# A change to a kernel

A Trainium2 kernel in Tile for eight cores. Each change is traced through the code before it is run; then its result is given, and at the end why.

## The inputs

From the reference program:

~~~python
kernel_name = 'mk_decoder_postln_d1_seqx_r8_56c187'
~~~

The reference program's inputs, by name, type and shape, before any split over the cores:

~~~text
x: bfloat16 [16, 128, 128]
ctx_1024: bfloat16 [16, 128, 128]
L0_attn_W_Q: bfloat16 [16, 64, 128]
L0_attn_b_Q: bfloat16 [16, 64]
L0_attn_W_K: bfloat16 [16, 64, 128]
L0_attn_b_K: bfloat16 [16, 64]
L0_attn_W_V: bfloat16 [16, 64, 128]
L0_attn_b_V: bfloat16 [16, 64]
L0_attn_W_O: bfloat16 [16, 128, 64]
L0_attn_b_O: bfloat16 [128]
L0_xattn_Wq: bfloat16 [1024, 128]
L0_xattn_bq: bfloat16 [1024]
L0_xattn_Wk: bfloat16 [1024, 128]
L0_xattn_bk: bfloat16 [1024]
L0_xattn_Wv: bfloat16 [1024, 128]
L0_xattn_bv: bfloat16 [1024]
L0_xattn_Wo: bfloat16 [128, 1024]
L0_xattn_bo: bfloat16 [128]
L0_ffn_routing_token: bfloat16 [128]
L0_ffn_light_gamma: bfloat16 [128]
L0_ffn_light_w1: bfloat16 [128, 64]
L0_ffn_light_b1: bfloat16 [64]
L0_ffn_light_w2: bfloat16 [64, 128]
L0_ffn_light_b2: bfloat16 [128]
L0_ffn_heavy_gamma: bfloat16 [128]
L0_ffn_heavy_w1: bfloat16 [128, 512]
L0_ffn_heavy_b1: bfloat16 [512]
L0_ffn_heavy_w2: bfloat16 [512, 128]
L0_ffn_heavy_b2: bfloat16 [128]
~~~

## The kernel

This version passes the check below.

~~~python
from concourse import mybir, bass
from concourse.masks import make_identity
BF = mybir.dt.bfloat16
F32 = mybir.dt.float32
I32 = mybir.dt.int32
ACT = mybir.ActivationFunctionType
ALU = mybir.AluOpType
AX = mybir.AxisListType
NB = 2
BIG = 1.0e30
SHIFT = 40.0
LO, HI = 1.0e-30, 1.0e30
CH = ((0, 1, 4, 5), (2, 3, 6, 7))
ORDER = (
    "Qp1 Qp0 Kp1 Ke1 Qe1 RTp Kp0 Qe0 Sp01 CXp CXe Vp0 RTe Ke0 Sp00 Se01 Ve0 WOp Vp1 Se00 Ap01 Ap00 WOe "
    "An01 An00 CSp Ve1 Sp11 XVp0 OTp0 CSe OTe0 Se11 Sp10 XKp1 Yr0 Se10 Ap10 XKe1 XVe0 Ap11 Yp0 An10 An11 "
    "Yst0 XKp0 OTp1 XQb0 OTe1 XVp1 XVd0 Ypow0 X10 XKe0 X1Tp0 Yr1 X1Te0 XSm01 XQp0 XVe1 XQe10 Yp1 XSm00 "
    "XKswap XQe00 XVd1 XSp01 GAp Yst1 Ypow1 XSp00 X11 XQb1 XSe01 GAe X1Tp1 XAp01 X1Te1 XSe00 GAv XQp1 "
    "XSm11 XQe11 XAn01 XAp00 XQe01 XSm10 XAn00 XSp11 XSp10 XOTp0 XWp XSe11 XSe10 XAp11 XWe XOTe0 XAn11 "
    "XAp10 Hb1 XYr0 XYp0 XAn10 XOTp1 GAw XYst0 XOTe1 Hb0 XYr1 XYpow0 XN0 XYp1 XYst1 XYpow1 X20 NTp0 NTe0 "
    "XN1 Hp0 NTp1 X21 TL He0 FYr0 NTe1 Hp1 FLv FYp0 He1 FYr1 FYp1 FYst0 FYst1 FYpow0 Yo0 FLp FYpow1 Yo1 "
    "FLe"
).split()
def input_shard_spec():
    sh = (("core_a", "core_b", "hbm"), None, None)
    return {"x": sh, "ctx_1024": sh}
def kernel(tc, ins, outs):
    nc = tc.nc
    V, S, G, PE = nc.vector, nc.scalar, nc.gpsimd, nc.tensor
    out = outs[0][:, :, :]
    ins = {k: v[tuple([slice(None)] * len(v.shape))] for k, v in ins.items()}
    with tc.sbuf_pool(name="sb", bufs=1) as sb, tc.psum_pool(name="ps", bufs=1) as ps:
        def big(name, dt=F32, shape=(128, 1024)):
            return ps.tile(list(shape), dt, name=name, tag="big", bufs=3)
        def small(name, dt=F32, shape=(128, 512)):
            return ps.tile(list(shape), dt, name=name, tag="sm", bufs=2)
        def cp(eng, o, i):
            if eng is S:
                S.copy(o, i)
            else:
                V.tensor_copy(o, i)
        def tload(name, src, eng, shape=(128, 1024), part=None):
            t = sb.tile(list(shape), BF, name=name)
            eng.dma_start_transpose(out=t[:], in_=src)
            return t
        def load(name, shape, src, eng):
            t = sb.tile(shape, BF, name=name)
            eng.dma_start(out=t[:], in_=src)
            return t
        warm = sb.tile([128, 512], BF, name="warm")
        V.memset(warm[:], 0.0)
        ident = sb.tile([128, 128], BF, name="ident")
        R = sb.tile([128, 128], BF, name="R")
        R2 = sb.tile([128, 128], BF, name="R2")
        w1l = sb.tile([128, 128], BF, name="w1l")
        w2l = sb.tile([128, 128], BF, name="w2l")
        G.memset(R[:], 0.0)
        make_identity(nc, ident[:])
        G.memset(R2[:], 0.0)
        G.memset(w1l[:], 0.0)
        G.memset(w2l[:], 0.0)
        x_sb = load("x_sb", [128, NB, 128], ins["x"].rearrange("b s d -> s b d"), nc.scalar)
        wqT = tload("wqT", ins["L0_attn_W_Q"].rearrange("h k d -> (h k) d"), nc.sync)
        bqT = load("bqT", [128, 8], ins["L0_attn_b_Q"].rearrange("(c i) k -> (i k) c", i=2), nc.scalar)
        wkT = tload("wkT", ins["L0_attn_W_K"].rearrange("h k d -> (h k) d"), nc.sync)
        ctx_sb = load("ctx_sb", [128, NB, 128], ins["ctx_1024"].rearrange("b s d -> s b d"), nc.scalar)
        wvT = tload("wvT", ins["L0_attn_W_V"].rearrange("h k d -> (h k) d"), nc.sync)
        wc = sb.tile([128, 8, 2, 64], BF, name="wc")
        for i in range(2):
            nc.scalar.dma_start(out=wc[:, :, i, :], in_=ins["L0_attn_W_O"][8 * i:8 * i + 8].rearrange("c d k -> d c k"))
        xkwT = tload("xkwT", ins["L0_xattn_Wk"], nc.sync)
        xvwT = tload("xvwT", ins["L0_xattn_Wv"], nc.sync)
        bvb = load("bvb", [128, 1024], ins["L0_xattn_bv"].unsqueeze(0).to_broadcast([128, 1024]), nc.sync)
        xqwT = tload("xqwT", ins["L0_xattn_Wq"], nc.sync)
        xwo_n = load("xwo_n", [128, 1024], ins["L0_xattn_Wo"], nc.sync)
        w1h = load("w1h", [128, 512], ins["L0_ffn_heavy_w1"], nc.sync)
        w2h = load("w2h", [128, 4, 128], ins["L0_ffn_heavy_w2"].rearrange("(c p) d -> p c d", p=128), nc.sync)
        r_xbk, r_xbv, r_xbq, r_bv, r_fin = 0, 16, 32, 40, 48
        r_b1, r_gam = 4, 9
        def row(t, r0, n, src, eng, c1=128):
            eng.dma_start(out=t[r0:r0 + n, 0:c1], in_=src)
        def dup(src):
            return src.rearrange("(h k) -> h k", k=64).unsqueeze(1).to_broadcast([16, 2, 64])
        G.dma_start(out=R[r_bv:r_bv + 8, :].rearrange("c (i k) -> c i k", i=2),
                            in_=ins["L0_attn_b_V"].rearrange("(i c) k -> c i k", i=2))
        row(R, r_fin + 0, 1, ins["L0_attn_b_O"].unsqueeze(0), G)
        G.dma_start(out=R[r_xbk:r_xbk + 16, :].rearrange("h (i k) -> h i k", i=2), in_=dup(ins["L0_xattn_bk"]))
        row(R, r_xbq, 8, ins["L0_xattn_bq"].rearrange("(h k) -> h k", k=128), G)
        row(R, r_fin + 1, 1, ins["L0_xattn_bo"].unsqueeze(0), G)
        row(R2, r_gam + 0, 1, ins["L0_ffn_heavy_gamma"].unsqueeze(0), G)
        row(R2, r_gam + 1, 1, ins["L0_ffn_light_gamma"].unsqueeze(0), G)
        row(R2, r_b1, 4, ins["L0_ffn_heavy_b1"].rearrange("(c p) -> c p", p=128), G)
        row(R2, r_b1 + 4, 1, ins["L0_ffn_light_b1"].unsqueeze(0), G, 64)
        row(R2, 2, 1, ins["L0_ffn_heavy_b2"].unsqueeze(0), G)
        row(R2, 3, 1, ins["L0_ffn_light_b2"].unsqueeze(0), G)
        G.dma_start(out=w1l[:, 0:64], in_=ins["L0_ffn_light_w1"])
        G.dma_start(out=w2l[0:64, :], in_=ins["L0_ffn_light_w2"])
        nshift = sb.tile([128, 1], F32, name="nshift")
        V.memset(nshift[:], -SHIFT)
        mhalf = sb.tile([128, 2], F32, name="mhalf")
        G.memset(mhalf[:], -0.5)
        ones = sb.tile([128, 2], F32, name="ones")
        G.memset(ones[:], 1.0)
        v_sb = sb.tile([128, NB, 16, 66], BF, name="v_sb")
        xv = sb.tile([128, NB, 16, 66], BF, name="xv")
        G.memset(v_sb[:, :, :, 64:66], 1.0)
        G.memset(xv[:, :, :, 64:66], 1.0)
        scr = sb.tile([128, 2], F32, name="scr")
        S.activation(scr[:, 0:1], nshift[:], ACT.Exp)
        mr8 = sb.tile([128, 8], BF, name="mr8")
        V.tensor_scalar(mr8[:], ident[:, 0:8], 1.0, BIG, op0=ALU.subtract, op1=ALU.mult)
        mlt = sb.tile([128, 16, 8], BF, name="mlt")
        V.tensor_copy(mlt[:], ident[:, 0:8].unsqueeze(1).to_broadcast([128, 16, 8]))
        ml = mlt[:].rearrange("p g s -> p (g s)")
        mr = mr8[:].unsqueeze(1).to_broadcast([128, 64, 8])
        rc_all = sb.tile([128, 64], F32, name="rc_all")
        def warmup(n, p=None):
            p = p or small("warm_p")
            for _ in range(n):
                PE.matmul(p[:, 0:512], warm[:, 0:128], warm[:], start=True, stop=True)
        def mm(o, l, r, start=False):
            PE.matmul(o, l, r, start=start, stop=True, skip_group_check=True)
        def rowsel(r):
            return ident[:, r:r + 1].to_broadcast([128, 128])
        warmup(6)
        def transpose2(name, src):
            p = small(name + "_p", BF, (128, 256))
            o = sb.tile([128, 256], BF, name=name)
            for b in range(NB):
                PE.transpose(p[:, b * 128:(b + 1) * 128], src[:, b, :], ident[:])
            V.tensor_copy(o[:], p[:])
            return o
        xT = transpose2("xT", x_sb)
        warmup(2)
        qT = sb.tile([128, 8, 256], BF, name="qT")
        kT = sb.tile([128, 8, 256], BF, name="kT")
        RT = sb.tile([128, 128], BF, name="RT")
        cst = sb.tile([128, 128], BF, name="cst")
        woT = sb.tile([128, 8, 128], BF, name="woT")
        xwoT = sb.tile([128, 8, 128], BF, name="xwoT")
        ctxT = sb.tile([128, 256], BF, name="ctxT")
        xkA = sb.tile([128, 16, 16, 8], BF, name="xkA")
        xkB = sb.tile([128, 16, 16, 8], BF, name="xkB")
        x1 = sb.tile([128, NB, 128], BF, name="x1")
        x2 = sb.tile([128, NB, 128], BF, name="x2")
        xn = sb.tile([128, NB, 128], BF, name="xn")
        y = sb.tile([128, NB, 128], BF, name="y")
        every = sb.tile([128, 8, 256], BF, name="every")
        gam = sb.tile([128, 2], F32, name="gam")
        fl = sb.tile([1, 1], I32, name="fl")
        st = {}
        def tmp(name, shape, dt=BF, bufs=2):
            return sb.tile(shape, dt, name=name, tag=name, bufs=bufs)
        def once(key, name, shape):
            if key not in st:
                st[key] = tmp(name, shape)
            return st[key]
        def flat(t):
            return t.rearrange("p a b -> p (a b)")
        def transpose8(dst, srcs):
            for c in range(8):
                PE.transpose(dst[:, c * 128:(c + 1) * 128], srcs(c), ident[:])
        def Qp(g, wT=None):
            p = st["Q", g] = big("q_p")
            for j, c in enumerate(CH[g]):
                mm(p[:, j * 256:(j + 1) * 256], (wT or wqT)[:, c * 128:(c + 1) * 128], xT[:], start=(j % 2 == 0))
        def split(o, p, g):
            return (o[:].rearrange("p (x g y) t -> p g x y t", x=2, g=2)[:, g],
                    p[:].rearrange("p (x y t) -> p x y t", x=2, y=2))
        def Qe(g):
            dst, src = split(qT, st["Q", g], g)
            bias = bqT[:].rearrange("p (x g y) -> p g x y", x=2, g=2)[:, g]
            for x in range(2):
                V.tensor_tensor(dst[:, x], src[:, x], bias[:, x].unsqueeze(2).to_broadcast([128, 2, 256]), op=ALU.add)
        def Kp(g):
            p = st["K", g] = big("k_p")
            for j, c in enumerate(CH[g]):
                mm(p[:, j * 256:(j + 1) * 256], wkT[:, c * 128:(c + 1) * 128], xT[:], start=(j % 2 == 0))
        def Ke(g):
            dst, src = split(kT, st["K", g], g)
            for x in range(2):
                S.copy(dst[:, x], src[:, x])
        def Vp(b):
            p = st["V", b] = big("v_p")
            for j in range(2):
                mm(p[:, j * 512:(j + 1) * 512], xT[:, b * 128:(b + 1) * 128], wvT[:, j * 512:(j + 1) * 512], start=True)
        def Ve(b):
            cp((V, S)[b], v_sb[:, b, :, 0:64], st["V", b][:].rearrange("p (h k) -> p h k", k=64))
        def sa_op(t, b, u, c):
            return t[64 * u:64 * u + 64, c, b * 128:(b + 1) * 128]
        def Sp(b, g, safe=False):
            p = st["S", b, g] = big("sa_s")
            for w in range(4):
                for u in range(2):
                    c = CH[g][w]
                    mm(p[:, u * 512 + w * 128:u * 512 + (w + 1) * 128], sa_op(kT, b, u, c), sa_op(qT, b, u, c), start=(w == 0))
            if safe:
                for r in range(8):
                    mm(p[:, r * 128:(r + 1) * 128], rowsel(g * 8 + r), st["mT", b][:])
        def expo(p, dst, safe):
            if safe:
                S.activation(dst, p, ACT.Exp, scale=0.125)
            else:
                S.activation(dst, p, ACT.Exp, scale=0.125, bias=nshift[:])
        def Se(b, g, safe=False):
            expo(st["S", b, g][:], once(("pT", b), "sa_pT", [128, 2, 2, 512])[:, g].rearrange("p u t -> p (u t)"), safe)
        def Ap(b, g):
            p = st["A", b, g] = big("sa_o")
            for u in range(2):
                for w in range(4):
                    mm(p[:, u * 512 + w * 66:u * 512 + w * 66 + 65], st["pT", b][:, g, u, w * 128:(w + 1) * 128],
                       v_sb[:, b, 2 * CH[g][w] + u, 0:65], start=(w == 0))
        def normalise(p, dst, rc):
            pv = p[:].rearrange("p (u f) -> p u f", u=2)[:, :, 0:264].rearrange("p u (w k) -> p u w k", k=66)
            V.reciprocal(rc.rearrange("p (u w) -> p u w", u=2), pv[:, :, :, 64])
            for u in range(2):
                V.tensor_tensor(dst[:, u], pv[:, u, :, 0:64].rearrange("p (i y) k -> p i y k", i=2),
                                rc[:, u * 4:u * 4 + 4].rearrange("p (i y) -> p i y", i=2).unsqueeze(3).to_broadcast([128, 2, 2, 64]),
                                op=ALU.mult)
        def An(b, g):
            on = once(("on", b), "sa_on", [128, 8, 2, 64])
            normalise(st["A", b, g], on[:].rearrange("p (g y u) i k -> p g u i y k", g=2, u=2)[:, g],
                      rc_all[:, 16 * b + 8 * g:16 * b + 8 * g + 8])
        def OTp(b):
            p = st["OT", b] = small("oT_p", BF, (128, 1024))
            on = st["on", b][:].rearrange("p c i k -> p c (i k)")
            transpose8(p, lambda c: on[:, c])
        def OTe(b):
            st["oT", b] = tmp("oT", [128, 8, 128])
            V.tensor_copy(flat(st["oT", b][:]), st["OT", b][:])
        def oproj(p, oT, w):
            for c in range(8):
                mm(p[:], oT[:, c, :], w[:, c, :])
        def Yr(b):
            p = st["y", b] = small("sa_y", F32, (128, 128))
            mm(p[:], xT[:, b * 128:(b + 1) * 128], ident[:], start=True)
            mm(p[:], ident[:], cst[:])
        def Yp(b):
            oproj(st["y", b], st["oT", b], woT)
        def stats(b):
            p = st["y", b]
            s6 = tmp("ln_st", [128, 6], F32, 4)
            V.bn_stats(s6[:], p[:])
            mv = st["mv", b] = tmp("ln_mv", [128, 2], F32, 4)
            V.bn_aggr(mv[:], s6[:])
            vv = st["vv", b] = tmp("ln_v", [128, 2], F32, 4)
            V.tensor_scalar_add(vv[:, 0:1], mv[:, 1:2], 1e-5)
        def rsqrt(b, n):
            vv = st["vv", b]
            G.tensor_tensor(vv[:, 0:n], vv[:, 0:n], mhalf[:, 0:n], op=ALU.pow)
        def centred(b, dst, j):
            V.tensor_scalar(dst[:, b, :], st["y", b][:], st["mv", b][:, 0:1], st["vv", b][:, j:j + 1],
                            op0=ALU.subtract, op1=ALU.mult)
        Yst, Ypow = stats, lambda b: rsqrt(b, 1)
        def X1(b):
            centred(b, x1, 0)
        def RTp():
            p = st["RT"] = small("RT_p", BF, (128, 128))
            PE.transpose(p[:], R[:], ident[:])
        def RTe():
            V.tensor_copy(RT[:], st["RT"][:])
        def WOp():
            p = st["WO"] = small("wo_p", BF, (128, 1024))
            transpose8(p, lambda c: wc[:, c].rearrange("d i k -> d (i k)"))
        def WOe():
            V.tensor_copy(flat(woT[:]), st["WO"][:])
        def CSp():
            p = st["CS"] = small("cst_p", F32, (128, 128))
            mm(p[:], rowsel(r_fin), R[:], start=True)
            for c in range(8):
                mm(p[:], RT[:, r_bv + c:r_bv + c + 1].to_broadcast([128, 128]), woT[:, c, :])
        def CSe():
            V.tensor_copy(cst[:], st["CS"][:])
        def CXp():
            p = st["CX"] = small("ctx_p", BF, (128, 256))
            for b in range(NB):
                PE.transpose(p[:, b * 128:(b + 1) * 128], ctx_sb[:, b, :], ident[:])
        def CXe():
            V.tensor_copy(ctxT[:], st["CX"][:])
        def XWp():
            p = st["XW"] = small("xwo_p", BF, (128, 1024))
            transpose8(p, lambda c: xwo_n[:, c * 128:(c + 1) * 128])
        def XWe():
            S.copy(flat(xwoT[:]), st["XW"][:])
        def XKp(g):
            p = st["XK", g] = big("px")
            for j in range(2):
                h0 = g * 8 + j * 4
                mm(p[:, j * 512:(j + 1) * 512], R[:],
                   ident[:, r_xbk + h0:r_xbk + h0 + 4].unsqueeze(2).to_broadcast([128, 4, 128]), start=True)
            for j in range(8):
                for b in range(NB):
                    mm(p[64 * b:64 * b + 64, j * 128:(j + 1) * 128], xkwT[:, (g * 8 + j) * 64:(g * 8 + j + 1) * 64],
                       ctxT[:, b * 128:(b + 1) * 128])
        def XKe(g):
            S.copy(xkA[:, :, g * 8:(g + 1) * 8, :], st["XK", g][:].rearrange("p (h s i) -> p i h s", h=8, s=8))
        def XKswap():
            nc.sync.dma_start(out=xkB[0:64], in_=xkA[64:128])
            nc.sync.dma_start(out=xkB[64:128], in_=xkA[0:64])
        def xkop(b, hh, si):
            t = xkA if hh == b else xkB
            return t[64 * hh:64 * hh + 64, si].rearrange("p h s -> p (h s)")
        def XVp(b):
            p = st["XV", b] = big("xv_p")
            for j in range(2):
                mm(p[:, j * 512:(j + 1) * 512], ctxT[:, b * 128:(b + 1) * 128], xvwT[:, j * 512:(j + 1) * 512], start=True)
        def XVe(b):
            vx = st["vx", b] = sb.tile([128, 16, 64], BF, name="vx%d" % b)
            for j in range(2):
                c = slice(j * 512, (j + 1) * 512)
                V.tensor_tensor(flat(vx[:])[:, c], st["XV", b][:, c], bvb[:, c], op=ALU.add)
        def XVd(b):
            dv = nc.dram_tensor("dv%d" % b, [16, 128, 64], BF)[:, :, :]
            nc.sync.dma_start(out=dv.rearrange("g t k -> t g k"), in_=st["vx", b][:])
            nc.sync.dma_start(out=xv[:, b, :, 0:64], in_=dv.rearrange("g (s i) k -> (g s) i k", s=8))
        def X1Tp(b):
            p = st["X1T", b] = small("x1T_p", BF, (128, 128))
            PE.transpose(p[:], x1[:, b, :], ident[:])
        def X1Te(b):
            st["x1T", b] = tmp("x1T", [128, 128])
            V.tensor_copy(st["x1T", b][:], st["X1T", b][:])
        def XQb(b):
            p = st["XQ", b] = big("xq_p")
            for j in range(2):
                mm(p[:, j * 512:(j + 1) * 512], R[:],
                   ident[:, r_xbq + 4 * j:r_xbq + 4 * j + 4].unsqueeze(2).to_broadcast([128, 4, 128]), start=True)
        def XQp(b):
            for h in range(8):
                mm(st["XQ", b][:, h * 128:(h + 1) * 128], xqwT[:, h * 128:(h + 1) * 128], st["x1T", b][:])
        def XQe0(b):
            once(("xq", b), "xq", [128, 16, 8, 8])
            cp(V, st["xq", b][:, :, 0:4, :], st["XQ", b][:, 0:512].rearrange("p (h s i) -> p i h s", h=4, s=8))
        def XQe1(b):
            once(("xq", b), "xq", [128, 16, 8, 8])
            cp(S, st["xq", b][:, :, 4:8, :], st["XQ", b][:, 512:1024].rearrange("p (h s i) -> p i h s", h=4, s=8))
        def xqop(b, hh, si):
            return st["xq", b][64 * hh:64 * hh + 64, si].rearrange("p h s -> p (h s)")
        def XSm(b, g):
            p = st["XS", b, g] = big("xa_s")
            for hh in range(2):
                mm(p[:, hh * 512:(hh + 1) * 512], ml, mr, start=True)
        def XSp(b, g, safe=False):
            p = st["XS", b, g]
            for w in range(8):
                for hh in range(2):
                    mm(p[:, hh * 512 + w * 64:hh * 512 + (w + 1) * 64], xkop(b, hh, g * 8 + w), xqop(b, hh, g * 8 + w))
            if safe:
                for w in range(8):
                    for hh in range(2):
                        mm(p[:, hh * 512 + w * 64:hh * 512 + (w + 1) * 64], rowsel(g * 8 + w),
                           st["mT", b][:, 64 * hh:64 * hh + 64])
        def XSe(b, g, safe=False):
            once(("xpT", b), "xa_pT", [128, 2, 8, 8, 2, 8])
            expo(st["XS", b, g][:].rearrange("p (u x s) -> p u x s", u=2, s=8),
                 st["xpT", b][:, g].rearrange("p i h u s -> p u (i h) s"), safe)
        def XAp(b, g):
            p = st["XA", b, g] = big("xa_o")
            for w in range(8):
                c0 = (w // 4) * 512 + (w % 4) * 66
                mm(p[:, c0:c0 + 65], st["xpT", b][:, g, w].rearrange("p h u s -> p (h u s)"),
                   xv[:, b, g * 8 + w, 0:65], start=(w % 4 == 0))
        def XAn(b, g):
            on = once(("xon", b), "xa_on", [128, 8, 2, 64])
            normalise(st["XA", b, g], on[:].rearrange("p (g u i) y k -> p g u i y k", g=2, u=2)[:, g],
                      rc_all[:, 32 + 16 * b + 8 * g:32 + 16 * b + 8 * g + 8])
        def XOTp(b):
            p = st["OT", b] = small("oT_p", BF, (128, 1024))
            on = st["xon", b][:].rearrange("p c i k -> p c (i k)")
            transpose8(p, lambda c: on[:, c])
        XOTe = OTe
        def XYr(b):
            p = st["y", b] = small("xa_y", F32, (128, 128))
            mm(p[:], ident[:], x1[:, b, :], start=True)
            mm(p[:], rowsel(r_fin + 1), R[:])
        def XYp(b):
            oproj(st["y", b], st["oT", b], xwoT)
        def XYst(b):
            stats(b)
            vv = st["vv", b]
            V.tensor_scalar(vv[:, 1:2], vv[:, 0:1], 1e-24 / 128.0, st["mv", b][:, 1:2], op0=ALU.mult, op1=ALU.max)
        def XYpow(b):
            rsqrt(b, 2)
        def XN(b):
            centred(b, xn, 1)
        def X2(b):
            centred(b, x2, 0)
        def NTp(b):
            p = st["NT", b] = small("xnT_p", BF, (128, 128))
            PE.transpose(p[:], xn[:, b, :], ident[:])
        def NTe(b):
            st["xnT", b] = tmp("xnT", [128, 128])
            V.tensor_copy(st["xnT", b][:], st["NT", b][:])
        def Hb(b):
            p = st["H", b] = big("ff_h")
            mm(p[:, 0:512], R2[:], ident[:, r_b1:r_b1 + 4].unsqueeze(2).to_broadcast([128, 4, 128]), start=True)
            mm(p[:, 512:640], R2[:], ident[:, r_b1 + 4:r_b1 + 5].to_broadcast([128, 128]), start=True)
        def Hp(b):
            p = st["H", b]
            for c in range(4):
                mm(p[:, c * 128:(c + 1) * 128], w1h[:, c * 128:(c + 1) * 128], st["xnT", b][:])
            mm(p[:, 512:640], w1l[:], st["xnT", b][:])
        def He(b):
            st["hh", b] = tmp("hh", [128, 5, 128])
            S.activation(flat(st["hh", b][:]), st["H", b][:, 0:640], ACT.Gelu)
        def FYr(b):
            p = st["y", b] = small("ff_y", F32, (128, 128))
            mm(p[:], ident[:], x2[:, b, :], start=True)
            for r in (2, 3):
                mm(p[:], rowsel(r), R2[:])
        def FYp(b):
            p, hh = st["y", b], st["hh", b]
            for c in range(4):
                mm(p[:], hh[:, c, :], w2h[:, c, :])
            mm(p[:], hh[:, 4, :], w2l[:])
        FYst, FYpow = stats, lambda b: rsqrt(b, 1)
        def Yo(b):
            centred(b, y, 0)
        def GAv():
            V.tensor_copy(every[:, 0, 0:2], R2[:, 0:2])
        def GAp():
            p = st["GA"] = small("gp", BF, (128, 128))
            PE.transpose(p[:], R2[:], ident[:])
        def GAe():
            V.tensor_copy(gam[:], st["GA"][:, r_gam:r_gam + 2])
        def GAw():
            G.tensor_scalar_mul(w1h[:], w1h[:], gam[:, 0:1])
            G.tensor_scalar_mul(w1l[:], w1l[:], gam[:, 1:2])
        def FLv():
            cl = st["cl"] = sb.tile([128, 64], F32, name="cl")
            V.tensor_scalar(cl[:], rc_all[:], LO, HI, op0=ALU.max, op1=ALU.min)
            V.tensor_tensor(cl[:], cl[:], rc_all[:], op=ALU.not_equal)
        def FLp():
            p = st["FL"] = small("flp", F32, (1, 64))
            PE.matmul(p[:], ones[:, 0:1], st["cl"][:], start=True, stop=True)
        def FLe():
            fls = sb.tile([1, 1], F32, name="fls")
            V.tensor_reduce(out=fls[:], in_=st["FL"][:], axis=AX.X, op=ALU.add)
            V.tensor_copy(fl[:], fls[:])
        steps = {k: f for k, f in locals().items() if callable(f)}
        def step(name):
            k = len(name)
            while name[:k] not in steps:
                k -= 1
            steps[name[:k]](*(int(c) for c in name[k:]))
        E = mybir.EngineType
        with tc.manual_schedule(engines={E.PE, E.Activation, E.DVE, E.Pool}):
            for name in ORDER:
                if name != "TL":
                    step(name)
        def transposed_max(b, nm):
            mp = small("mp", BF, (128, 128))
            PE.transpose(mp[:], nm[:], ident[:])
            st["mT", b] = tmp("mT", [128, 128])
            V.tensor_copy(st["mT", b][:], mp[:])
        def sa_max(b):
            nm = tmp("nm", [128, 128])
            V.memset(nm[:], 0.0)
            for g in range(2):
                p = big("sa_n")
                for w in range(4):
                    for u in range(2):
                        c = CH[g][w]
                        mm(p[:, u * 512 + w * 128:u * 512 + (w + 1) * 128], sa_op(qT, b, u, c), sa_op(kT, b, u, c), start=(w == 0))
                V.tensor_reduce(out=nm[:, g * 8:g * 8 + 8], in_=p[:].rearrange("p (a t) -> p a t", t=128),
                                axis=AX.X, op=ALU.max, negate=True)
            transposed_max(b, nm)
        def xa_max(b):
            nm = tmp("nm", [128, 128])
            V.memset(nm[:], 0.0)
            for q4 in range(4):
                p = big("xa_n")
                for hh in range(2):
                    mm(p[:, hh * 512:(hh + 1) * 512], ml, mr, start=True)
                    for w in range(4):
                        mm(p[64 * hh:64 * hh + 64, hh * 512 + w * 128:hh * 512 + (w + 1) * 128],
                           xqop(b, hh, q4 * 4 + w), xkop(b, hh, q4 * 4 + w))
                for hh in range(2):
                    pr = slice(64 * hh, 64 * hh + 64)
                    V.tensor_reduce(out=nm[pr, q4 * 4:q4 * 4 + 4],
                                    in_=p[pr, hh * 512:(hh + 1) * 512].rearrange("p (a t) -> p a t", t=128),
                                    axis=AX.X, op=ALU.max, negate=True)
            transposed_max(b, nm)
        bad = nc.values_load(fl[0:1, 0:1], min_val=0, max_val=128 * 64)
        with tc.If(bad > 0):
            for b in range(NB):
                for k in ("pT", "on", "xq", "xpT", "xon"):
                    st.pop((k, b))
                sa_max(b)
                for g in range(2):
                    Sp(b, g, True)
                    Se(b, g, True)
                for g in range(2):
                    Ap(b, g)
                    An(b, g)
                for f in (OTp, OTe, Yr, Yp, Yst, Ypow, X1, X1Tp, X1Te, XQb, XQp, XQe0, XQe1):
                    f(b)
                xa_max(b)
                for g in range(2):
                    XSm(b, g)
                    XSp(b, g, True)
                    XSe(b, g, True)
                for g in range(2):
                    XAp(b, g)
                    XAn(b, g)
                for f in (XOTp, XOTe, XYr, XYp, XYst, XYpow, XN, X2, NTp, NTe, Hb, Hp, He, FYr, FYp, FYst, FYpow, Yo):
                    f(b)
        with tc.collective(replica_groups=[list(range(8))], shared_outs=[every[:]], sems=1) as cc:
            (recv,) = cc.sems
            cc.remote_dma_broadcast_einops(every[:], y[:].rearrange("p b d -> p (b d)"), remote_sem=recv,
                                           repeat="R p f -> S p R f")
            cc.wait_inc(recv, 16, acquire=[every[:]])
        nc.sync.dma_start(out=out.rearrange("(r b) s d -> s (r b) d", r=8),
                          in_=every[:].rearrange("p r (b d) -> p (r b) d", d=128))
~~~

## The check

Each version is built for the chip and then run in the instruction-level simulator with its race detector on. The run must end, and the outputs must be finite and agree with the reference within bounds. A version can fail by a data race, a semaphore race, a deadlock, NaN or inf, wrong values, a read of memory that it has not written, or a refusal by the build. The simulator fills memory that was never written with NaN and refuses most reads of bytes that still belong to an earlier tile. Tile gives a tile its slot at its first write; tiles of one tag take their slots in the order in which the code first writes them, while other ready work may be reordered; a deadlock over slots is found when the kernel is built.

## Change 1, to the kernel above

~~~diff
--- before.py
+++ after.py
@@ -12,14 +12,13 @@
 LO, HI = 1.0e-30, 1.0e30
 CH = ((0, 1, 4, 5), (2, 3, 6, 7))
 ORDER = (
-    "Qp1 Qp0 Kp1 Ke1 Qe1 RTp Kp0 Qe0 Sp01 CXp CXe Vp0 RTe Ke0 Sp00 Se01 Ve0 WOp Vp1 Se00 Ap01 Ap00 WOe "
-    "An01 An00 CSp Ve1 Sp11 XVp0 OTp0 CSe OTe0 Se11 Sp10 XKp1 Yr0 Se10 Ap10 XKe1 XVe0 Ap11 Yp0 An10 An11 "
-    "Yst0 XKp0 OTp1 XQb0 OTe1 XVp1 XVd0 Ypow0 X10 XKe0 X1Tp0 Yr1 X1Te0 XSm01 XQp0 XVe1 XQe10 Yp1 XSm00 "
-    "XKswap XQe00 XVd1 XSp01 GAp Yst1 Ypow1 XSp00 X11 XQb1 XSe01 GAe X1Tp1 XAp01 X1Te1 XSe00 GAv XQp1 "
-    "XSm11 XQe11 XAn01 XAp00 XQe01 XSm10 XAn00 XSp11 XSp10 XOTp0 XWp XSe11 XSe10 XAp11 XWe XOTe0 XAn11 "
-    "XAp10 Hb1 XYr0 XYp0 XAn10 XOTp1 GAw XYst0 XOTe1 Hb0 XYr1 XYpow0 XN0 XYp1 XYst1 XYpow1 X20 NTp0 NTe0 "
-    "XN1 Hp0 NTp1 X21 TL He0 FYr0 NTe1 Hp1 FLv FYp0 He1 FYr1 FYp1 FYst0 FYst1 FYpow0 Yo0 FLp FYpow1 Yo1 "
-    "FLe"
+    "Qp0 Kp0 Qp1 RTp Qe0 Kp1 Qe1 Ke0 Ke1 Sp00 CXp RTe Vp0 CXe Sp01 Se00 Ve0 WOp Vp1 Se01 Ve1 Ap00 WOe "
+    "An00 Ap01 An01 CSp Sp11 CSe XVp0 Se11 OTp0 XVe0 Sp10 Ap11 Se10 Yr0 XKp0 OTe0 Ap10 Yp0 An11 An10 Yst0 "
+    "Ypow0 XKp1 GAv OTp1 X10 XKe0 XVp1 XKe1 X1Tp0 OTe1 XVw0 XQb0 X1Te0 XKswap Yr1 XWp Yp1 XVe1 XQp0 Yst1 "
+    "Ypow1 XSm01 XQe00 XQb1 XVd0 X11 XQe10 XSp01 XWe XVw1 X1Tp1 XSm00 X1Te1 XQp1 XSe01 XQe11 XSp00 XAp01 "
+    "XQe01 XSm11 GAp XSe00 XAn01 XSp11 XVd1 XAp00 XSm10 XSe11 GAe XSp10 XAp11 XSe10 XAn00 TL XYr0 XOTp0 "
+    "XAp10 Hb0 XAn11 GAw XOTe0 XAn10 XYp0 XOTp1 XYst0 XYpow0 XOTe1 XYr1 XN0 XYp1 X20 XYst1 XYpow1 Hb1 "
+    "NTp0 NTe0 Hp0 FYa FYr0 XN1 X21 NTp1 XKs He0 FYr1 NTe1 Hp1 He1 FYp0 FYp1 FLv FYst FYpow FLp FLe Yo"
 ).split()
 def input_shard_spec():
     sh = (("core_a", "core_b", "hbm"), None, None)
@@ -103,8 +102,10 @@
         G.memset(ones[:], 1.0)
         v_sb = sb.tile([128, NB, 16, 66], BF, name="v_sb")
         xv = sb.tile([128, NB, 16, 66], BF, name="xv")
+        vx = sb.tile([128, NB, 16, 66], BF, name="vx")
+        selb = sb.tile([128, 128], BF, name="selb")
         G.memset(v_sb[:, :, :, 64:66], 1.0)
-        G.memset(xv[:, :, :, 64:66], 1.0)
+        G.memset(vx[:, :, :, 64:66], 1.0)
         scr = sb.tile([128, 2], F32, name="scr")
         S.activation(scr[:, 0:1], nshift[:], ACT.Exp)
         mr8 = sb.tile([128, 8], BF, name="mr8")
@@ -113,6 +114,7 @@
         V.tensor_copy(mlt[:], ident[:, 0:8].unsqueeze(1).to_broadcast([128, 16, 8]))
         ml = mlt[:].rearrange("p g s -> p (g s)")
         mr = mr8[:].unsqueeze(1).to_broadcast([128, 64, 8])
+        V.tensor_tensor(selb[:], ident[:, 2:3].to_broadcast([128, 128]), ident[:, 3:4].to_broadcast([128, 128]), op=ALU.add)
         rc_all = sb.tile([128, 64], F32, name="rc_all")
         def warmup(n, p=None):
             p = p or small("warm_p")
@@ -131,7 +133,7 @@
             V.tensor_copy(o[:], p[:])
             return o
         xT = transpose2("xT", x_sb)
-        warmup(2)
+        warmup(1)
         qT = sb.tile([128, 8, 256], BF, name="qT")
         kT = sb.tile([128, 8, 256], BF, name="kT")
         RT = sb.tile([128, 128], BF, name="RT")
@@ -144,7 +146,7 @@
         x1 = sb.tile([128, NB, 128], BF, name="x1")
         x2 = sb.tile([128, NB, 128], BF, name="x2")
         xn = sb.tile([128, NB, 128], BF, name="xn")
-        y = sb.tile([128, NB, 128], BF, name="y")
+        y = sb.tile([128, 2, 128], BF, name="y")
         every = sb.tile([128, 8, 256], BF, name="every")
         gam = sb.tile([128, 2], F32, name="gam")
         fl = sb.tile([1, 1], I32, name="fl")
@@ -294,8 +296,9 @@
                        ctxT[:, b * 128:(b + 1) * 128])
         def XKe(g):
             S.copy(xkA[:, :, g * 8:(g + 1) * 8, :], st["XK", g][:].rearrange("p (h s i) -> p i h s", h=8, s=8))
+        def XKs():
+            nc.sync.dma_start(out=xkB[0:64], in_=xkA[64:128])
         def XKswap():
-            nc.sync.dma_start(out=xkB[0:64], in_=xkA[64:128])
             nc.sync.dma_start(out=xkB[64:128], in_=xkA[0:64])
         def xkop(b, hh, si):
             t = xkA if hh == b else xkB
@@ -305,14 +308,16 @@
             for j in range(2):
                 mm(p[:, j * 512:(j + 1) * 512], ctxT[:, b * 128:(b + 1) * 128], xvwT[:, j * 512:(j + 1) * 512], start=True)
         def XVe(b):
-            vx = st["vx", b] = sb.tile([128, 16, 64], BF, name="vx%d" % b)
             for j in range(2):
                 c = slice(j * 512, (j + 1) * 512)
-                V.tensor_tensor(flat(vx[:])[:, c], st["XV", b][:, c], bvb[:, c], op=ALU.add)
+                V.tensor_tensor(vx[:, b, 8 * j:8 * j + 8, 0:64], st["XV", b][:, c].rearrange("p (g k) -> p g k", k=64),
+                                bvb[:, c].rearrange("p (g k) -> p g k", k=64), op=ALU.add)
+        def XVw(b):
+            st["dv", b] = nc.dram_tensor("dv%d" % b, [16, 128, 66], BF)[:, :, :]
+            nc.sync.dma_start(out=st["dv", b].rearrange("g t k -> t g k"), in_=vx[:, b])
         def XVd(b):
-            dv = nc.dram_tensor("dv%d" % b, [16, 128, 64], BF)[:, :, :]
-            nc.sync.dma_start(out=dv.rearrange("g t k -> t g k"), in_=st["vx", b][:])
-            nc.sync.dma_start(out=xv[:, b, :, 0:64], in_=dv.rearrange("g (s i) k -> (g s) i k", s=8))
+            nc.sync.dma_start(out=xv[:, b].rearrange("p i k -> p (i k)"),
+                              in_=st["dv", b].rearrange("g (s i) k -> (g s) (i k)", s=8))
         def X1Tp(b):
             p = st["X1T", b] = small("x1T_p", BF, (128, 128))
             PE.transpose(p[:], x1[:, b, :], ident[:])
@@ -402,19 +407,35 @@
         def He(b):
             st["hh", b] = tmp("hh", [128, 5, 128])
             S.activation(flat(st["hh", b][:]), st["H", b][:, 0:640], ACT.Gelu)
+        def FYa():
+            st["fy"] = small("ff_y", F32, (128, 2, 128))
+            mm(st["fy"][:], selb[:], R2[:].unsqueeze(1).to_broadcast([128, 2, 128]), start=True)
         def FYr(b):
-            p = st["y", b] = small("ff_y", F32, (128, 128))
-            mm(p[:], ident[:], x2[:, b, :], start=True)
-            for r in (2, 3):
-                mm(p[:], rowsel(r), R2[:])
+            for j in range(2):
+                mm(st["fy"][64 * b:64 * b + 64, j, :], ident[:, j::2], x2[:, b, :])
         def FYp(b):
-            p, hh = st["y", b], st["hh", b]
-            for c in range(4):
-                mm(p[:], hh[:, c, :], w2h[:, c, :])
-            mm(p[:], hh[:, 4, :], w2l[:])
-        FYst, FYpow = stats, lambda b: rsqrt(b, 1)
-        def Yo(b):
-            centred(b, y, 0)
+            hh = st["hh", b]
+            for j in range(2):
+                p = st["fy"][64 * b:64 * b + 64, j, :]
+                for c in range(4):
+                    mm(p, hh[:, c, j::2], w2h[:, c, :])
+                mm(p, hh[:, 4, j::2], w2l[:])
+        def FYst():
+            p = st["fy"]
+            s6 = tmp("fl_st", [128, 2, 6], F32)
+            mv = st["fmv"] = tmp("fl_mv", [128, 2, 2], F32)
+            vv = st["fvv"] = tmp("fl_v", [128, 2], F32)
+            for j in range(2):
+                V.bn_stats(s6[:, j, :], p[:, j, :])
+            for j in range(2):
+                V.bn_aggr(mv[:, j, :], s6[:, j, :])
+            V.tensor_scalar_add(vv[:], mv[:, :, 1], 1e-5)
+        def FYpow():
+            G.tensor_tensor(st["fvv"][:], st["fvv"][:], mhalf[:], op=ALU.pow)
+        def Yo():
+            for j in range(2):
+                V.tensor_scalar(y[:, j, :], st["fy"][:, j, :], st["fmv"][:, j, 0:1], st["fvv"][:, j:j + 1],
+                                op0=ALU.subtract, op1=ALU.mult)
         def GAv():
             V.tensor_copy(every[:, 0, 0:2], R2[:, 0:2])
         def GAp():
@@ -443,7 +464,7 @@
                 k -= 1
             steps[name[:k]](*(int(c) for c in name[k:]))
         E = mybir.EngineType
-        with tc.manual_schedule(engines={E.PE, E.Activation, E.DVE, E.Pool}):
+        with tc.manual_schedule(engines={E.PE, E.Activation, E.DVE, E.Pool, E.SP}):
             for name in ORDER:
                 if name != "TL":
                     step(name)
@@ -502,12 +523,13 @@
                 for g in range(2):
                     XAp(b, g)
                     XAn(b, g)
-                for f in (XOTp, XOTe, XYr, XYp, XYst, XYpow, XN, X2, NTp, NTe, Hb, Hp, He, FYr, FYp, FYst, FYpow, Yo):
+                for f in (XOTp, XOTe, XYr, XYp, XYst, XYpow, XN, X2, NTp, NTe, Hb, Hp, He):
                     f(b)
+            for f in (FYa, lambda: FYr(0), lambda: FYp(0), lambda: FYr(1), lambda: FYp(1), FYst, FYpow, Yo):
+                f()
         with tc.collective(replica_groups=[list(range(8))], shared_outs=[every[:]], sems=1) as cc:
             (recv,) = cc.sems
-            cc.remote_dma_broadcast_einops(every[:], y[:].rearrange("p b d -> p (b d)"), remote_sem=recv,
+            cc.remote_dma_broadcast_einops(every[:], flat(y[:]), remote_sem=recv,
                                            repeat="R p f -> S p R f")
             cc.wait_inc(recv, 16, acquire=[every[:]])
-        nc.sync.dma_start(out=out.rearrange("(r b) s d -> s (r b) d", r=8),
-                          in_=every[:].rearrange("p r (b d) -> p (r b) d", d=128))
+        nc.sync.dma_start(out=out.rearrange("(r b) (s j) d -> (b s) r (j d)", r=8, j=2), in_=every[:])
~~~

### Trace

1. The diff, hunk by hunk.
- `ORDER`: new sequence; new steps `XVw`, `XKs`, `FYa`; `FYst`, `FYpow`, `Yo` lose their index. Tags `big` (3 slots) and `sm` (2 slots).
- Setup: `vx` [128,2,16,66], `selb` [128,128]; the ones columns move from `xv` to `vx`.
- `selb` is the sum of identity columns 2 and 3, broadcast; `warmup(2)` becomes `warmup(1)`.
- `XKswap` keeps only `xkB[64:128]`; `XKs` takes `xkB[0:64]`.
- `XVe`, `XVw`, `XVd`: rows of 66 through `dv`.
- `FYa`, `FYr`, `FYp`, `FYst`, `FYpow`, `Yo`: one PSUM tile [128,2,128] for both batches, partitions 64b..64b+63, tokens `j::2`.
- `manual_schedule` also takes `E.SP`.
- The fallback calls the new tail once; the output DMA is rearranged.

2. Does the `big` tag run out of slots? First writes run Q0, K0, Q1, K1, S00, V0, S01, V1, A00, A01, S11, XV0, S10, A11, XK0, A10, XK1, XV1, XQ0, XS01, XQ1, XS00, XA01, XS11, XA00, XS10, XA11, XA10, H0, H1. First trips: K1 needs Q0 free, and `Qe0` stands before `Kp1`; S00 needs K0, and `Ke0` is before `Sp00`. Middle: XS00 needs XQ0, and `XQe00 ... XQe10` precede `XSm00`; XS11 needs XQ1, and `XQe11 ... XQe01` precede `XSm11`. Last: XA10 needs XA00 (`XAn00` earlier), H0 needs XS10 (`XSe10` earlier), H1 needs XA11 (`XAn11` earlier). Never more than three are live.

3. Does `sm` run out? WO follows `RTe`, CS follows `CXe`, OT0 follows `WOe`, y0 follows `CSe`, X1T0 follows `X10`, y1 follows `OTe1`, X1T1 follows `X11`, GA follows `XWe`. The tight place is `XYr0 XOTp0 ... XOTe0 ... XOTp1 ... XOTe1 XYr1`: XY0 stays live until `X20`, while the other slot passes from OT0 to OT1 to XY1. Strict rotation would give XOT1 the slot of XY0. The earlier order had XY0, OT1, XY1 with `X20` after `XYr1`, which strict rotation also could not serve, so a free slot is taken. Then `X20` frees XY0, NT0 uses it until `NTe0`, `FYa` takes it, and `NTp1` follows `XN1 X21`. Two live at most.

4. Do the step names parse? `step` strips trailing characters until a key matches. `XKswap` and `XKs` match whole; `FYst`, `FYpow` and `Yo` are called with no arguments, as defined. `XQe00` gives `XQe0(0)`. These close.

5. The V path. `XVe` writes columns 0:64 of `vx`; the memset `vx[:, :, :, 64:66]` supplies the rest. `XVw` writes `dv` as [16,128,66]. `XVd` reads `(g s) (i k)`: s steps 16·66 = 1056 elements, g steps 8·1056 = 8448 = 128·66, so it is one partition stride with 1056 contiguous elements, and `xv[:, b]` is 16·66 = 1056 wide. `XVw0` precedes `XVd0`, and `XVw1` precedes `XVd1`; `XVd0` precedes `XAp01`, and `XVd1` precedes `XAp11`. The Trainium skill's DMA page warns that a queue does not order a DMA that reads what an earlier one wrote; a completion wait is needed. Both access the tensor `dv`, for which Tile generates the semaphores, and naming SP in the schedule removes none of them.

6. The K swap. Reads:
`t = xkA if hh == b else xkB` and `return t[64 * hh:64 * hh + 64, si]`.
For b=0: hh=0 reads `xkA[0:64]`, and hh=1 reads `xkB[64:128]`. For b=1: hh=0 reads `xkB[0:64]`, and hh=1 reads `xkA[64:128]`.
Writes: `XKswap` now does only `xkB[64:128]` from `xkA[0:64]`; `xkB[0:64]` comes from `XKs` alone.
Positions: `XKswap` comes after `XKe0` and `XKe1` and before `XSp01`, so b=0 is served. `XSp11` stands after `XAn01`, and `XSp10` after `GAe`. `XKs` stands at `NTp1 XKs He0`, far behind both.
Question: could something else fill `xkB[0:64]` before `XSp11`? `xkB` is allocated with no memset, and a search for writes finds only the two DMAs.

7. Could scheduling lift `XKs` ahead of `XSp11`? Dependencies follow the traced order: `XSp11` and `XSp10` read those bytes first, so the later DMA write must wait for them. SP is also now in the manual schedule. On every schedule, `XSp(1,1)` at w=0, hh=0 feeds `xkB[0:64, 8]` as the stationary operand before any write. The slot belongs to `xkB` from the `XKswap` write, but partitions 0..63 hold the never-written fill, which is NaN. All eight w trips, and the eight of `XSp10`, do the same.

8. Does the fallback hide it? NaN scores, if any were formed, would go through `XSe1x` and `XAp1x` into `rc_all`; `FLv` might count them as bad, and the `If` block would then recompute b=1 after `XKs` has filled the tile. That repair would come after the unwritten read has already taken place, so it cannot undo the finding.

9. The light tail. `fy` is 2·128·4 = 1024 bytes per partition, within one bank. `FYa` starts the bank over all 128 partitions: `selb` has ones in rows 2 and 3, so it sums the two bias rows of `R2`. `FYr(b)` then accumulates 64-partition outputs at bases 0 and 64 from `ident[:, j::2]`, with `has_written` already set in every quadrant, as the PSUM page of the Trainium skill describes. `X20` precedes `FYr0`, and `X21` precedes `FYr1`. `FYst` reads each j separately with 128 values, `mv[:, :, 1]` is [128,2], and `Yo` writes `y[:, j, :]`. The output `(b s) r (j d)` matches: b steps 128·128 = 64·256 elements, s steps 256.

10. Other places. `GAw` follows `GAe` and precedes `Hp0`. Growth is about 4.5 KiB per partition (`vx` 4224 bytes, `selb` 256), less the two old `vx` tiles, 4096 bytes, so space barely changes.

11. Weighing: slots, the V path and the new tail hold. The late `XKs` leaves `xkB[0:64]` unwritten when `XSp11` reads it, with certainty and on any schedule. The forecast is a failure by reading never-written memory; the same fill may alternatively be reported as NaN on the way.

Verdict before the run: it reads memory that it has not written, or goes out of bounds (chance of passing: 4 in 100).

### Result

The version read memory that it had not written, or went out of bounds.

~~~text
concourse.bass_interp.WorkerFailure: Worker process crashed during simulation: 1 (exit code 1), 2 (exit code 1), 3 (exit code 1), 4 (exit code 1), 5 (exit code 1), 6 (exit code 1), 7 (exit code 1), 8 (exit code 1)
Worker 1 raised RuntimeError: Attempt to read data for sbuf tensor xkB_199 (id: 46) accessed memory that's uninitialized
(The other workers' errors are in this exception's `raised`, and on stderr.)
~~~

## Trying a fix

Steps 6 and 7 found this fault: `xkB_199` in the message is `xkB`, whose partitions 0 to 63 only `XKs` writes, while `XSp11` reads them earlier. `XKs` must follow `XKe1` and precede `XSp11`; behind `XVw1` it stays separate from `XKswap`.

~~~diff
--- before.py
+++ after.py
@@ -16,8 +16,8 @@
     "An00 Ap01 An01 CSp Sp11 CSe XVp0 Se11 OTp0 XVe0 Sp10 Ap11 Se10 Yr0 XKp0 OTe0 Ap10 Yp0 An11 An10 Yst0 "
     "Ypow0 XKp1 GAv OTp1 X10 XKe0 XVp1 XKe1 X1Tp0 OTe1 XVw0 XQb0 X1Te0 XKswap Yr1 XWp Yp1 XVe1 XQp0 Yst1 "
-    "Ypow1 XSm01 XQe00 XQb1 XVd0 X11 XQe10 XSp01 XWe XVw1 X1Tp1 XSm00 X1Te1 XQp1 XSe01 XQe11 XSp00 XAp01 "
+    "Ypow1 XSm01 XQe00 XQb1 XVd0 X11 XQe10 XSp01 XWe XVw1 XKs X1Tp1 XSm00 X1Te1 XQp1 XSe01 XQe11 XSp00 XAp01 "
     "XQe01 XSm11 GAp XSe00 XAn01 XSp11 XVd1 XAp00 XSm10 XSe11 GAe XSp10 XAp11 XSe10 XAn00 TL XYr0 XOTp0 "
     "XAp10 Hb0 XAn11 GAw XOTe0 XAn10 XYp0 XOTp1 XYst0 XYpow0 XOTe1 XYr1 XN0 XYp1 X20 XYst1 XYpow1 Hb1 "
-    "NTp0 NTe0 Hp0 FYa FYr0 XN1 X21 NTp1 XKs He0 FYr1 NTe1 Hp1 He1 FYp0 FYp1 FLv FYst FYpow FLp FLe Yo"
+    "NTp0 NTe0 Hp0 FYa FYr0 XN1 X21 NTp1 He0 FYr1 NTe1 Hp1 He1 FYp0 FYp1 FLv FYst FYpow FLp FLe Yo"
 ).split()
 def input_shard_spec():
~~~

`XKe0` and `XKe1` have filled `xkA` before `XKs`, and `XSp11` and `XSp10` now wait for its write. The move allocates no tile and adds no wait on a later step, so the slot counts stay at three and two. The remaining risk is a fault in the new paired tail or the output layout, which the first error hid; their index arithmetic agrees, so passing is likely. Chance of passing: 90 in 100.

The patched version passed the check.

The run confirms that the moved `XKs` removes the unwritten read; the patched version was not run on a chip. It is a cure, and it adds the order that the data need. It gives up placing that copy behind the batch 1 scores. The forecast's "adds no wait on a later step" is false: `XSp11` and `XSp10` wait for the copy. The tail passed with the rest and was not tested alone.

## Why change 1 failed

Program order decides: Tile orders a read behind the writes traced before it, and a write traced later can only wait for the read. In straight-line code that Tile orders, a DMA placed behind its reader therefore never supplies it. Before the change, both halves were copied in one `XKswap`, ahead of every `XSp` step.

A chip would be harmed (not run): batch 1's first pass would use whatever SBUF held, and finite stale keys need not trip `FLv`.

The trace in hindsight. Step 6 decided it, and step 7 rightly closed the lifting of the DMA; both hold.

In step 3, strict rotation over GA, XY0, XOT0 and XOT1 does put XOT1 on XY0's slot, as the step says. The step inferred the builder's choice of a free slot from the passing kernel. The failing run got past the build, so no slot deadlock was found and the space sufficed.

That run said nothing of the values from step 9's tail. The patched version keeps the tail unchanged and passes with it.

To carry over. When one helper that fills two halves of a buffer is split into separately scheduled steps, find the first reader of each half in the new order and check that its own writer stands before it.
